# A change to a kernel

A Trainium2 kernel in raw Bass. Each change is traced through the code before it is run; then its result is given, and at the end why.

## The reference

~~~python
import numpy as np
import jax
import jax.numpy as jnp
def _softmax(x, axis=-1):
    return jax.nn.softmax(x, axis=axis)
def _gelu(x):
    return jax.nn.gelu(x, approximate=True)
def _silu(x):
    return jax.nn.silu(x)
def _sigmoid(x):
    return jax.nn.sigmoid(x)
def _layernorm(x, axis=-1, eps=1e-05):
    m = jnp.mean(x, axis=axis, keepdims=True)
    v = jnp.var(x, axis=axis, keepdims=True)
    return (x - m) / jnp.sqrt(v + eps)
def _scatter_add(tgt, idx, src, axis=0):
    return tgt.at[idx].add(src)
def _segment_sum(src, seg, n):
    return jax.ops.segment_sum(src, seg, n)
kernel_name = 'mk_gnn_preln_d2_gnn_r8_deb663'
def setup_inputs(seed: int=0):
    np.random.seed(seed)
    _w = jnp.asarray
    def _rec_inputs():
        import jax
        import jax.numpy as jnp
        _gk = jax.random.key(seed)
        x = -0.0005121 + 1.001 * jax.random.normal(jax.random.fold_in(_gk, 1), (12500, 32), jnp.float32)
        _s = jax.random.randint(jax.random.fold_in(_gk, 2), (200000,), 0, 12500, jnp.int32)
        _d = jax.random.randint(jax.random.fold_in(_gk, 3), (200000,), 0, 12500, jnp.int32)
        _loop = jnp.arange(12500, dtype=jnp.int32)
        src = jnp.concatenate([_s, _d, _loop])
        dst = jnp.concatenate([_d, _s, _loop])
        _o = jnp.argsort(dst, stable=True)
        src = src[_o]
        dst = dst[_o]
        edge_type_86 = jax.random.randint(jax.random.fold_in(_gk, 12), (412500,), 0, 86, jnp.int32)
        return (x, src, dst, edge_type_86)
    x, src, dst, edge_type_86 = _rec_inputs()
    def _L0_gnn_setup():
        import jax, jax.numpy as jnp
        import numpy as np
        N_NODES = 12500
        N_EDGES = 200000
        DIM1 = 32
        LEAKY_SLOPE = 0.01
        key = jax.random.key(seed)
        k1, k2, k3, k4 = jax.random.split(key, 4)
        h = jax.random.normal(k1, (N_NODES, DIM1), dtype=jnp.float32)
        attn_w = jax.random.normal(k2, (2 * DIM1,), dtype=jnp.float32) * (1.0 / np.sqrt(2 * DIM1))
        src = jax.random.randint(k3, (N_EDGES,), 0, N_NODES, dtype=jnp.int32)
        dst = jax.random.randint(k4, (N_EDGES,), 0, N_NODES, dtype=jnp.int32)
        return {'h': h, 'attn_w': attn_w, 'src': src, 'dst': dst}
    _L0_gnn_all = _L0_gnn_setup()
    _L0_gnn_in = {k: v for k, v in _L0_gnn_all.items() if k in ('attn_w',)}
    del _L0_gnn_all
    def _L1_gnn_setup():
        import jax, jax.numpy as jnp
        import numpy as np
        N_NODES = 6250
        N_EDGES = 100000
        INP_DIM = 32
        OUT_DIM = 32
        ATTN_DIM = 32
        NUM_RELS = 86
        NUM_BASES = 16
        GAMMA = 0.0
        key = jax.random.key(seed)
        ks = jax.random.split(key, 12)
        return {'h': jax.random.normal(ks[0], (N_NODES, INP_DIM), jnp.float32), 'weight': jax.random.normal(ks[1], (NUM_BASES, INP_DIM, OUT_DIM), jnp.float32), 'w_comp': jax.random.normal(ks[2], (NUM_RELS, NUM_BASES), jnp.float32), 'self_loop_weight': jax.random.normal(ks[3], (INP_DIM, OUT_DIM), jnp.float32), 'A1_w': jax.random.normal(ks[4], (ATTN_DIM, INP_DIM), jnp.float32), 'A1_b': jax.random.normal(ks[5], (ATTN_DIM,), jnp.float32), 'A2_w': jax.random.normal(ks[6], (ATTN_DIM, INP_DIM), jnp.float32), 'A2_b': jax.random.normal(ks[7], (ATTN_DIM,), jnp.float32), 'rel_emb': jax.random.normal(ks[8], (NUM_RELS, ATTN_DIM), jnp.float32), 'src': jax.random.randint(ks[9], (N_EDGES,), 0, N_NODES, jnp.int32), 'dst': jax.random.randint(ks[10], (N_EDGES,), 0, N_NODES, jnp.int32), 'etype': jax.random.randint(ks[11], (N_EDGES,), 0, NUM_RELS, jnp.int32)}
    _L1_gnn_all = _L1_gnn_setup()
    _L1_gnn_in = {k: v for k, v in _L1_gnn_all.items() if k in ('weight', 'w_comp', 'self_loop_weight', 'A1_w', 'A1_b', 'A2_w', 'A2_b', 'rel_emb')}
    del _L1_gnn_all
    return {'x': x, 'src': src, 'dst': dst, 'edge_type_86': edge_type_86, 'L0_gnn_attn_w': _L0_gnn_in['attn_w'], 'L1_gnn_weight': _L1_gnn_in['weight'], 'L1_gnn_w_comp': _L1_gnn_in['w_comp'], 'L1_gnn_self_loop_weight': _L1_gnn_in['self_loop_weight'], 'L1_gnn_A1_w': _L1_gnn_in['A1_w'], 'L1_gnn_A1_b': _L1_gnn_in['A1_b'], 'L1_gnn_A2_w': _L1_gnn_in['A2_w'], 'L1_gnn_A2_b': _L1_gnn_in['A2_b'], 'L1_gnn_rel_emb': _L1_gnn_in['rel_emb']}
def reference(x, src, dst, edge_type_86, L0_gnn_attn_w, L1_gnn_weight, L1_gnn_w_comp, L1_gnn_self_loop_weight, L1_gnn_A1_w, L1_gnn_A1_b, L1_gnn_A2_w, L1_gnn_A2_b, L1_gnn_rel_emb):
    import jax
    import jax.numpy as jnp
    def _L0_gnn_ref(h, attn_w, src, dst):
        import jax, jax.numpy as jnp
        import numpy as np
        N_NODES = 12500
        N_EDGES = 200000
        DIM1 = 32
        LEAKY_SLOPE = 0.01
        N, d = h.shape
        s_src = h @ attn_w[:d]
        s_dst = h @ attn_w[d:]
        e = s_src[src] + s_dst[dst]
        e = jnp.where(e >= 0, e, LEAKY_SLOPE * e)
        m = jax.ops.segment_max(e, dst, num_segments=N)
        ex = jnp.exp(e - m[dst])
        denom = jax.ops.segment_sum(ex, dst, num_segments=N)
        alpha = ex / denom[dst]
        out = jax.ops.segment_sum(h[src] * alpha[:, None], dst, num_segments=N)
        return out
    def _L1_gnn_ref(h, weight, w_comp, self_loop_weight, A1_w, A1_b, A2_w, A2_b, rel_emb, src, dst, etype):
        import jax, jax.numpy as jnp
        import numpy as np
        N_NODES = 6250
        N_EDGES = 100000
        INP_DIM = 32
        OUT_DIM = 32
        ATTN_DIM = 32
        NUM_RELS = 86
        NUM_BASES = 16
        GAMMA = 0.0
        E = src.shape[0]
        N = h.shape[0]
        x = h[src]
        y = h[dst]
        c = w_comp[etype]
        xb = jnp.einsum('ei,bio->ebo', x, weight)
        msg = jnp.einsum('eb,ebo->eo', c, xb)
        x_hat = x @ A1_w.T + A1_b
        y_hat = y @ A2_w.T + A2_b + rel_emb[etype]
        scale = jnp.sqrt(jnp.asarray(INP_DIM, h.dtype))
        a = jnp.tanh(jax.nn.relu(jnp.sum(x_hat * y_hat, axis=-1) / scale))
        a = jnp.where(a > GAMMA, a, jnp.zeros_like(a))
        nei = jax.ops.segment_sum(a[:, None] * msg, dst, num_segments=N)
        last_e = jax.ops.segment_max(jnp.arange(E, dtype=jnp.int32), dst, num_segments=N)
        last_e = jnp.clip(last_e, 0, E - 1)
        curr = h[src[last_e]] @ self_loop_weight
        in_deg = jax.ops.segment_sum(jnp.ones((E,), h.dtype), dst, num_segments=N)
        h_new = jnp.where((in_deg > 0)[:, None], nei + curr, jnp.zeros_like(nei))
        return jax.nn.relu(h_new)
    h = jnp.maximum(_layernorm(x, axis=-1), 0.0)
    x = x + _L0_gnn_ref(h, L0_gnn_attn_w, src, dst)
    h = jnp.maximum(_layernorm(x, axis=-1), 0.0)
    x = x + _L1_gnn_ref(h, L1_gnn_weight, L1_gnn_w_comp, L1_gnn_self_loop_weight, L1_gnn_A1_w, L1_gnn_A1_b, L1_gnn_A2_w, L1_gnn_A2_b, L1_gnn_rel_emb, src, dst, edge_type_86)
    return x
_drawn_inputs = setup_inputs
def setup_inputs(seed=0):
    import zlib
    import numpy as np
    out = dict(_drawn_inputs(seed))
    spreads = {}
    factors = {}
    for name, (base, spread) in spreads.items():
        noise = np.random.default_rng([zlib.crc32(name.encode()), seed]).standard_normal(out[name].shape)
        drawn = base * np.exp(spread * noise) if base else spread * noise
        out[name] = jnp.asarray(drawn.astype(out[name].dtype))
    for name, factor in factors.items():
        out[name] = (out[name] * factor).astype(out[name].dtype)
    return out
~~~

## The kernel

This version passes the check below. Parts that the changes do not touch are left out, as marked.

~~~python
from contextlib import ExitStack
import concourse.bass as bass
from concourse import mybir
fp32 = mybir.dt.float32
bf16 = mybir.dt.bfloat16
u32 = mybir.dt.uint32
ALU = mybir.AluOpType
ACT = mybir.ActivationFunctionType
AX = mybir.AxisListType
P = 128
N, D, E = 12500, 32, 412500
RELS, BASES = 86, 16
J = 98
NP = P * J
K = 62
GROUPS = 52
T = K * GROUPS
EP = P * T
EB = 512
# ... lines 20 to 48 stand in the diff
        self.engine, self.sem, self.base, self.count, self.per = engine, sem, 0, 0, None
    def done(self, ins):
        ins.then_inc(self.sem, 1)
        self.count += 1
        self.engine.wait_ge(self.sem, self.base + self.count)
    def enter(self, iteration, per):
        self.start, self.per = self.count, per
        self.base, self.count = self.start + iteration * per, 0
# ... lines 57 to 59 left out
def build(nc, x, src, dst, etype, attn_w, weight, w_comp, self_w, a1_w, a1_b, a2_w, a2_b, rel_emb, out):
# ... lines 61 to 72 left out
    table_d = dram("layer1_rows", (NP * RP, W1))
    yhat_d = dram("y_hat", (NP, D))
    z1_d = dram("y_hat_at_starts", (EP, D))
    r1_d = dram("layer1_scans", (EP, 2 * D))
    with ExitStack() as ctx:
        def sb(name, shape, dt=fp32):
            return ctx.enter_context(nc.sbuf_tensor(name, shape, dt))
# ... lines 80 to 86 stand in the diff
        yhat = agg[:, :, :].rearrange("p j c -> p (j c)")[:, 0:J * D].rearrange("p (j c) -> p j c", c=D)
        shared = sb("weights_and_zeros", [P, WC + 3 * WC // 2 + K * D // 2])
        wall = shared[0:D + 1, 0:WC]
        wlow, wa, wb = (shared[:, WC + i * WC // 2:WC + (i + 1) * WC // 2].bitcast(bf16) for i in range(3))
        wlow = wlow[0:D + 1, :]
        zeros = shared[:, WC + 3 * WC // 2:WC + 3 * WC // 2 + K * D // 2]
        wbias = sb("bias_parts", [3, CN], bf16)
# ... lines 94 to 113 left out
        idx = sb("edge_row_index", [P, NB, K], u32)
# ... lines 115 to 119 left out
        ylast = sb("last_y_hat", [P, D])
        rel_u = sb("slot_u", [P, R8], u32)
        slots = sb("slot", [P, R8])
        rel = sb("relation_of_edge", [P, 2, K1], u32)
        crow = sb("carry_row", [P, 2 * D])
# ... lines 125 to 132 stand in the diff
                n *= s
            assert at + n <= AW
            v = arena[:, at:at + n]
            if dt is not None:
                v = v.bitcast(dt)
                shape = shape[:-1] + [shape[-1] * (2 if dt == bf16 else 1)]
            if len(shape) == 2:
                v = v.rearrange("p (a b) -> p a b", b=shape[1])
            if len(shape) == 3:
                v = v.rearrange("p (a b c) -> p a b c", b=shape[1], c=shape[2])
            return v
        place_at = [0]
        def take(shape, dt=None):
            v = view(place_at[0], shape, dt)
            n = 1
            for size in shape:
                n *= size
            place_at[0] += n
            return v
        srci, eti, dsti, dstf = (view(i * T, [T], dt) for i, dt in enumerate((u32, u32, u32, None)))
        samples = view(4 * T, [NEB])
        junk = sdst_e[:, 0:T]
        blocks = view(0, [SB, EB])
        le = view(SB * EB, [SH, EB])
        par = view(4 * T + NEB, [T], u32)
        sq0 = sdst_e[:, 0:J * D].rearrange("p (j c) -> p j c", c=D)
# ... lines 159 to 165 stand in the diff
        r0t = take([D + 1, K + 1])
        x0x = take([D + 1, K + 1])
        e0 = take([K])
        el0 = take([K])
# ... lines 170 to 177 left out
        tb = view(0, [TB, RP, W1])
        place_at[0] = TB * RP * W1
        hsp = take([J + 1, P], bf16)
        hT = take([TB, P], bf16)
        centered = zeros[:, 0:JQ * D].rearrange("p (j c) -> p j c", c=D)
# ... lines 183 to 192 stand in the diff
        pr = spare[:, 0:K1 * (D + R8)].rearrange("p (k c) -> p k c", c=D + R8)
        ct1 = spare[:, K1 * (D + R8):K1 * (D + R8) + 2 * P]
        cn1 = spare[:, K1 * (D + R8) + 2 * P:K1 * (D + R8) + 3 * P]
        sums1 = view(0, [J, 2 * D])
        ps = ctx.enter_context(nc.psum_tensor("ps", [P, 8, 512], fp32))
# ... lines 198 to 201 left out
        x0b = ps[:, 5, 0:K]
        sdp = ps[:, 6, 0:K]
        neg0p, slope0 = (ps[:, 7, i * K:(i + 1) * K] for i in range(2))
# ... lines 205 to 214 stand in the diff
        s_x = sem("s_x")
        s_w = sem("s_w")
# ... lines 217 to 244 left out
        s_zero1_d = sem("s_zero1_d")
# ... lines 246 to 249 left out
        s_idx0 = [sem(f"s_idx0_{i}") for i in range(NB)]
        s_g0 = [sem(f"s_g0_{i}") for i in range(NB)]
# ... lines 252 to 258 left out
        s_r0_d = [sem(f"s_r0_d{i}") for i in range(NB)]
# ... lines 260 to 273 left out
        s_wplaced = sem("s_wplaced")
# ... lines 275 to 278 left out
        s_wrel = sem("s_wrel")
# ... lines 280 to 283 left out
        s_ev_act = sem("s_ev_act")
        s_ev_dve = sem("s_ev_dve")
        s_tb = [sem(f"s_tb{i}") for i in range(TB)]
# ... lines 287 to 290 left out
        s_idx1 = [sem(f"s_idx1_{i}") for i in range(2)]
        s_g1 = [sem(f"s_g1_{i}") for i in range(2)]
        s_g1_free = sem("s_g1_free")
        s_z1 = sem("s_z1")
        s_rel = [sem(f"s_rel{i}") for i in range(2)]
        s_lg = sem("s_lg")
        s_yl = sem("s_yl")
        s_zp = sem("s_zp")
        s_z1_used = sem("s_z1_used")
        s_scan1 = sem("s_scan1")
        s_th = sem("s_th")
        s_r1 = sem("s_r1")
        s_r1_d = [sem(f"s_r1_d{i}") for i in range(2)]
        s_r1_free = sem("s_r1_free")
        s_self = sem("s_self")
# ... lines 306 to 310 left out
        PARTS = len(ready) - 1
        part_of = [q for q in range(PARTS) for _ in range(ready[q], ready[q + 1])]
        cols = [0] + [r - 1 for r in ready[1:-1]] + [J]
        assert all(c % TB == 0 for c in cols[:-1]) and max(b - a for a, b in zip(ready, ready[1:])) <= JQ
        AHEAD = 2 * JQ
        INDEX, START = 10, 6
        halves = [slice(0, J // 2), slice(J // 2, J)]
        whole = P - 1
        cuts = [(0, 112), (112, 124), (124, 127)]
        e_rest, n_rest = E - whole * T, N - whole * J
        def edges(ap, lo, hi):
            return ap[lo * T:hi * T].rearrange("(p t) -> p t", t=T)
        def nodes(ap, lo, hi):
            return ap[lo * J:hi * J, :].rearrange("(p j) c -> p j c", j=J)
        def flat(ap):
            return ap.rearrange("p c k -> p (c k)")
        def by_edge(ap):
            return ap[:, :, 1:].rearrange("p c k -> p k c")
        def spread(ap, shape):
            return ap.unsqueeze(len(ap.shape)).to_broadcast(shape)
        block = ctx.enter_context(nc.Block())
        @block.sync
        def _(sp):
# ... lines 334 to 341 left out
            def load_edges(tile, ap, landed):
                ap = ap.bitcast(u32)
                for lo, hi in cuts:
                    sp.dma_start(tile[lo:hi, :], edges(ap, lo, hi)).then_inc(landed, 16)
                sp.dma_start(tile[whole:P, 0:e_rest],
                             ap[whole * T:E].rearrange("(p t) -> p t", p=1)).then_inc(landed, 16)
# ... lines 348 to 369 left out
            sp.dma_start(basis.rearrange("b (i o) -> b i o", o=D), weight).then_inc(s_w, 16)
            sp.dma_start(comp_t[:, :], w_comp.rearrange("r b -> b r"), allow_slow_non_contiguous=True)\
                .then_inc(s_w, 16)
            sp.dma_start(rel_t[:, :], rel_emb.rearrange("r a -> a r"), allow_slow_non_contiguous=True) \
# ... lines 374 to 382 stand in the diff
            quarter = T // 4
            for i in range(4):
                sp.dma_start(z0_d.rearrange("(p t) c -> p (t c)", t=T)[:, i * quarter:(i + 1) * quarter],
                             zeros[:, 0:quarter]).then_inc(s_zero_d, 16)
            sp.wait_ge(s_row, 1)
            sp.dma_start(row_d.rearrange("(p t) c -> p (t c)", t=T), rowi).then_inc(s_index_d, 16)
            sp.dma_start(rel_d.rearrange("(p t) c -> p (t c)", t=T), par).then_inc(s_index_d, 16)
            sp.dma_start(end_d[0:1].rearrange("(a b) -> a b", a=1), zeros[0:1, 0:1]).then_inc(s_end_d, 16)
# ... lines 391 to 396 left out
            row_c = row_d.rearrange("(p t) c -> p (t c)", t=T)
            sp.wait_ge(s_z0_d, 16 * J)
            sp.dma_start(z0, z0_d.rearrange("(p t) c -> p (t c)", t=T)).then_inc(s_z0, 16)
# ... lines 400 to 406 stand in the diff
                    sp.dma_start(to[(i + 1) * D:(i + 2) * D, :], part[0:D, :]).then_inc(s_wplaced, 16)
            sp.wait_ge(s_src_d, 16)
            z1_h = z1_d.rearrange("(p k t) c -> p k (t c)", p=P, t=K // 2)
            r0_c = r0_d.rearrange("(p t) c -> p t c", t=T)
            def store0(b, g, turn):
                sp.wait_ge(s_r0, g + 1)
                sp.dma_start(r0_c[:, bass.ds(g * K, K), :], r0).then_inc(s_r0_d[b], 16)
                sp.wait_ge(s_r0_d[b], 16 * turn)
                sp.sem_inc(s_r0_free, 1)
                sp.dma_start(z1_h[:, bass.ds(g * 2, 2), :], zeros[:, :].unsqueeze(1).to_broadcast([P, 2, K * D // 2])) \
                    .then_inc(s_zero1_d, 16)
            with sp.Fori(0, QUADS - 1) as it:
                for b in range(NB):
                    store0(b, NB * it + b, it + 1)
                    sp.dma_start(idx[:, b, :], src_c[:, bass.ds((NB * it + b + NB) * K, K)]).then_inc(s_idx0[b], 16)
            for b in range(NB):
                store0(b, GROUPS - NB + b, QUADS)
            for b in range(2):
                sp.wait_ge(s_g0[b], 16 * K * QUADS)
                sp.dma_start(idx[:, b, 0:K1], row_c[:, b * K1:(b + 1) * K1]).then_inc(s_idx1[b], 16)
            t_j = table_d.rearrange("(p j r) c -> p j (r c)", j=J, r=RP)
# ... lines 428 to 435 stand in the diff
                    store_table((u + 1) % TB, TB * it + u + 1)
                    sp.wait_ge(s_tb[u], 16 * (it + 1))
# ... lines 438 to 440 left out
            for b in range(TB):
                sp.wait_ge(s_tb[b], 16 * len(range(b, J, TB)))
            sp.sem_inc(s_tb_free, 1)
            sp.wait_ge(s_z1_d, 16 * J)
# ... lines 445 to 457 stand in the diff
            for b in range(2):
                load_rel(b, b * K1)
            with sp.Fori(0, PAIRS1 - 1) as it:
                for b in range(2):
                    sp.wait_ge(s_zp, 2 * it + b + 1)
                    load1((2 * it + b + 1) * K1)
                    sp.wait_ge(s_g1[b], 16 * K1 * (it + 1))
                    sp.dma_start(idx[:, b, 0:K1], row_c[:, bass.ds((2 * it + b + 2) * K1, K1)]) \
                        .then_inc(s_idx1[b], 16)
                    store1(b, 2 * it + b, it + 1)
# ... lines 468 to 475 stand in the diff
                at = slice(q * JQ, (q + 1) * JQ)
                for lo, hi in cuts:
# ... lines 478 to 480 left out
                if n > 0:
                    at = slice(q * JQ, q * JQ + n)
                    sp.dma_start(out[whole * J:N, :].rearrange("(p j) c -> p j c", p=1)[:, at, :],
                                 xt[whole:P, at, :]).then_inc(s_out_d, 16)
                    stores += 1
            sp.wait_ge(s_out_d, stores * 16)
            sp.wait_ge(s_zero1_d, 16 * GROUPS)
            sp.wait_ge(s_feat0_d, 16)
            sp.wait_ge(s_sdst_d, 16)
            sp.wait_ge(s_yhat_d, 16)
            sp.wait_ge(s_cfix_d, 32)
        @block.gpsimd
        def _(pool):
            def gather(tile, table, index, done):
                pool.indirect_dma_start(tile, None, table, bass.IndirectOffsetOnAxis(ap=index, axis=0)) \
                    .then_inc(done, 16)
            pool.iota(nid_u[:, :], [[1, J]], base=0, channel_multiplier=J).then_inc(s_pool_init, 1)
            pool.iota(cbase_u[:, :], [[0, 1]], base=0, channel_multiplier=T).then_inc(s_pool_init, 1)
            pool.iota(rel_u[:, :], [[1, R8]], base=0, channel_multiplier=0).then_inc(s_pool_init, 1)
# ... lines 500 to 534 left out
            with pool.Fori(1, QUADS) as it:
                for b in range(NB):
                    pool.wait_ge(s_idx0[b], 16 * it)
                    pool.wait_ge(s_g0_free, NB * it + b - 1)
# ... lines 539 to 541 left out
            def fix(rows, width, all_stored, groups, turn):
                pool.wait_ge(all_stored, groups + 1)
                gather(crow[:, 0:width], rows, cedge_u[:, 0:1], s_crow)
                pool.wait_ge(s_cfix, turn)
                pool.indirect_dma_start(rows, bass.IndirectOffsetOnAxis(ap=cedge_u[:, 0:1], axis=0),
                                        cfix[:, 0:width], None).then_inc(s_cfix_d, 16)
                pool.wait_ge(s_cfix_d, 16 * turn)
            fix(r0_d, W0, s_r0_free, GROUPS, 1)
            for j in range(AHEAD):
                gather(agg[:, j, :], r0_d, last[:, j:j + 1], s_agg0[part_of[j]])
            pool.wait_ge(s_zero1_d, 16 * GROUPS)
            for j in range(J):
                for i in range(j + AHEAD, min(j + AHEAD + 1, J)):
                    gather(agg[:, i, :], r0_d, last[:, i:i + 1], s_agg0[part_of[i]])
                pool.wait_ge(s_ev_act, 6 * j + 12)
                pool.indirect_dma_start(z1_d, bass.IndirectOffsetOnAxis(ap=scat[:, j:j + 1], axis=0),
# ... lines 558 to 560 left out
            for b in range(2):
                pool.wait_ge(s_idx1[b], 16)
                pool.wait_ge(s_g1_free, b + 1)
# ... lines 564 to 568 left out
            with pool.Fori(1, PAIRS1) as it:
                for b in range(2):
                    pool.wait_ge(s_idx1[b], 16 * (it + 1))
                    pool.wait_ge(s_g1_free, 2 * it + b + 1)
# ... lines 573 to 579 stand in the diff
        def _(act):
            for i, at in enumerate(halves):
# ... lines 582 to 587 left out
            act.activation(identb[:, :], ident[:, :], ACT.Copy).then_inc(s_identb, 1)
            act.wait_ge(s_wps, 1)
            per = 5
            for q in range(0, D, per):
                n = min(per, D - q)
# ... lines 593 to 599 stand in the diff
                b = u % 2
                act.wait_ge(s_d0, g + 1)
                act.activation(x0b, d0[:, K:2 * K], ACT.Exp)
                act.activation(x0x[:, :, 1:K + 1], d0[:, 0:K].unsqueeze(1).to_broadcast([P, D + 1, K]), ACT.Exp) \
                    .then_inc(s_x0, 1)
                if more:
                    act.activation(sdp, sdst_e[:, bass.ds((g + 1) * K, K)], ACT.Copy).then_inc(s_sdp, 1)
# ... lines 607 to 609 left out
                act.activation(r0[:, :, 0:D + 1], by_edge(r0t), ACT.Copy).then_inc(s_r0, 1)
# ... lines 611 to 624 left out
            act.sem_inc(s_ev_act, 6)
            def take_transposed(b):
                act.activation(hT[:, b, :], ps[:, 7, 0:2 * P], ACT.Copy).then_inc(s_hT, 1)
            act.wait_ge(s_tp, 1)
            take_transposed(0)
            def slot(n, b):
                act.wait_ge(s_tp, n + 2)
                act.wait_ge(s_pnode, n + 1)
                take_transposed((b + 1) % TB)
# ... lines 634 to 646 stand in the diff
            for c in range(PARTS):
# ... lines 648 to 652 left out
                with act.Fori(0, count // TB) as it:
                    for u in range(TB):
# ... lines 655 to 680 stand in the diff
            with act.Fori(0, PAIRS1 - 1) as it:
# ... lines 682 to 688 stand in the diff
            pe.wait_ge(s_kblk, 1)
            bas = basis.rearrange("b (i o) -> b i o", o=D)
            for q in range(D):
                nc.tensor.matmul(ps[0:D, q // 5, q % 5 * RELS:(q % 5 + 1) * RELS], bas[:, :, q], comp_t[:, :],
# ... lines 693 to 696 left out
            pe.wait_ge(s_wrel, 8)
# ... lines 698 to 707 left out
            pe.wait_ge(s_wplaced, 9 * 16)
# ... lines 709 to 715 left out
            pe.nop(nofuse=True).then_inc(s_pnode, 1)
            def slot(n, b):
# ... lines 718 to 720 left out
                for q in range(6):
                    if q % 2 == 0:
# ... lines 723 to 735 stand in the diff
                    .then_inc(s_pnode, 1)
# ... lines 737 to 749 left out
            nc.tensor.transpose(ps[:, 1, 0:D], cn1[0:D, :], ident[0:D, 0:D]).then_inc(s_cb, 1)
        @block.vector
        def _(v):
            order = Order(v, s_v)
# ... lines 754 to 756 left out
            v.memset(srci[:, pad:T], 0)
            v.memset(eti[:, pad:T], 0)
            v.memset(prev, -1.0)
# ... lines 760 to 768 stand in the diff
            v.tensor_copy(slots[:, :], rel_u[:, :])
# ... lines 770 to 772 left out
            def layer_norm(at, count, xc, sq, to):
                sm, wide = small[:, at], [P, count, D]
# ... lines 775 to 779 left out
                v.tensor_scalar(sm, sm, 1.0 / D, EPS, ALU.mult, ALU.add).then_inc(s_sqrt_in, 1)
# ... lines 781 to 792 left out
            for i, at in enumerate(halves):
                v.wait_ge(s_sq, i + 1)
                done(v.tensor_reduce(small[:, at], sq0[:, at, :], AX.X, ALU.add))
                v.tensor_scalar(small[:, at], small[:, at], 1.0 / D, EPS, ALU.mult, ALU.add).then_inc(s_var, 1)
# ... lines 797 to 802 left out
            v.tensor_copy(idx[:, :, :].rearrange("p b k -> p (b k)"), srci[:, 0:NB * K]).then_inc(s_idx_first, 1)
# ... lines 804 to 807 left out
            v.tensor_reduce(feat0[:, :, D + 1], sq0, AX.X, ALU.add).then_inc(s_feat0, 1)
            v.wait_ge(s_feat0, 1)
            weighted(1)
            v.tensor_reduce(small[:, :], sq0, AX.X, ALU.add).then_inc(s_sdst, 1)
            v.wait_ge(s_sdst, 1)
            v.wait_ge(s_in, 8 * 16)
            v.tensor_copy(dstf, dsti).then_inc(s_dstf, 1)
# ... lines 815 to 821 stand in the diff
            v.wait_ge(s_row, 1)
# ... lines 823 to 838 left out
            for q in range(J // SH):
                v.wait_ge(s_blk[q % 2], 16 * SH * (q // 2 + 1))
                at, half = slice(q * SH, (q + 1) * SH), q % 2 * SH
# ... lines 842 to 857 left out
            v.wait_ge(s_w, 160)
            v.wait_ge(s_wrel, 8)
# ... lines 860 to 869 left out
            v.tensor_tensor_scan(sdst_e[:, 0:T], cont[:, :], z0, y0init, ALU.mult, ALU.add).then_inc(s_sde, 1)
# ... lines 871 to 875 left out
            with v.Fori(0, QUADS) as it:
                order.enter(it, 6 * NB)
                for u in range(NB):
# ... lines 879 to 884 left out
                    v.wait_ge(s_g0[u], 16 * K * (it + 1))
# ... lines 886 to 897 left out
                    v.tensor_tensor_scan(flat(r0t), flat(x0x), flat(b0t), 0.0, ALU.mult, ALU.add).then_inc(s_scan0, 1)
# ... lines 899 to 904 left out
            v.tensor_scalar(cin[:, 2, :], thr.to_broadcast([P, F]), BIG, -BIG, ALU.mult, ALU.add).then_inc(s_cin, 1)
# ... lines 906 to 928 left out
            done(v.tensor_scalar(crow[:, 0:F], crow[:, 0:F], e1, None, ALU.mult))
            v.tensor_copy(cfix[:, F:F + 1], mnew)
            v.scalar_tensor_tensor(out=cfix[:, 0:F], in0=cnb[:, 0, :], scalar=e2, in1=crow[:, 0:F], op0=ALU.mult,
                                   op1=ALU.add).then_inc(s_cfix, 1)
            v.memset(hsp[:, J, :], 0.0)
            v.wait_ge(s_zero1_d, 16 * GROUPS)
            def finish(q):
                at, count = slice(ready[q], ready[q + 1]), ready[q + 1] - ready[q]
                wide = [P, count, D]
                xc, sq = centered[:, 0:count, :], squares[:, 0:count, :]
# ... lines 939 to 956 left out
            v.memset(one[:, 14:15], 0.0).then_inc(s_ev_dve, 3)
# ... lines 958 to 967 stand in the diff
                if 1 <= c < PARTS - 1:
                    finish(c + 1)
                count = cols[c + 1] - cols[c]
                with v.Fori(0, count // TB) as it:
                    for u in range(TB):
                        slot(cols[c] + TB * it + u, u)
                for u in range(count % TB):
# ... lines 975 to 1018 stand in the diff
            done(v.tensor_copy(ct1[0:D, :], ps[0:D, 0, 0:2 * P]))
            v.tensor_tensor_scan(cn1[0:D, 1:P], ct1[0:D, P:P + C], ct1[0:D, 0:C], 0.0, ALU.mult, ALU.add) \
# ... lines 1021 to 1025 left out
            v.scalar_tensor_tensor(out=cfix[:, 0:D], in0=cnb[:, 0, 0:D], scalar=cont[:, 0:1], in1=crow[:, 0:D],
                                   op0=ALU.mult, op1=ALU.add).then_inc(s_cfix, 1)
# ... lines 1028 to 1051 left out
~~~

## The check

Each version is built for the chip and then run in the instruction-level simulator with its race detector on. The run must end, and the outputs must be finite and agree with the reference within bounds. A version can fail by a data race, a semaphore race, a deadlock, NaN or inf, wrong values, a read of memory that it has not written, or a refusal by the build. The simulator fills memory that was never written with NaN and refuses most reads of bytes that still belong to an earlier tile.

## Change 1, to the kernel above

~~~diff
--- before.py
+++ after.py
@@ -20,29 +20,32 @@
 NEB = EP // EB
 SB = 14
 SH = SB // 2
-K1 = K // 2
+K1 = 24
 GROUPS1 = T // K1
 PAIRS1 = GROUPS1 // 2
+KT = T - GROUPS1 * K1
 NB = 4
 QUADS = GROUPS // NB
 F0 = D + 2
 W0 = D + 2
-R8 = 8
+R8 = 16
 RP = -(-RELS // R8)
 SLOTS = RP * R8
-M1 = R8 * D
-X1 = M1 + R8
-W1 = X1 + 2 * D
+X1 = R8
+M1 = X1 + 2 * D
+W1 = M1 + R8 * D
+STORED = (RP - 1) * W1 + M1 + (RELS - (RP - 1) * R8) * D
 CN = 3 * D + SLOTS
 CHUNKS = 7
 TB = 3
 JQ = J // CHUNKS
-WC = SLOTS * D + CN
+WC = RELS * D + CN
 PB = 512 // D
 BIG = 1.0e38
 FAR = 4.0e6
 SLOPE = 0.01
 EPS = 1e-5
+assert PB == R8 and GROUPS1 % 2 == 0 and 0 < KT < K1
 assert E <= EP and T * (P - 1) < E and N <= NP and EP % EB == 0 and J % SB == 0
 class Order:
     def __init__(self, engine, sem):
@@ -80,7 +83,6 @@
         def sem(name):
             return ctx.enter_context(nc.semaphore(name))
         cont = sb("same_dst_as_before", [P, T])
-        sdst_e = sb("dst_score_of_edge", [P, T])
         xt = sb("x_nodes", [P, J, D])
         h = sb("h_nodes", [P, J, D])
         agg = sb("aggregate_nodes", [P, J, W0])
@@ -125,8 +127,10 @@
         cin = sb("carry_in", [P, 3, D + 1])
         cfix = sb("carry_fixed", [P, 2 * D])
         cnb = sb("carry_back", [P, 2, D + 1])
-        AW = 25800
+        LOW = 25800
+        AW = LOW + T
         arena = sb("arena", [P, AW])
+        sdst_e = arena[:, LOW:AW]
         def view(at, shape, dt=None):
             n = 1
             for s in shape:
@@ -159,7 +163,7 @@
         rowi = eti
         z0 = view(0, [T])
         place_at[0] = 0
-        g0_from_top = view(AW - NB * K * F0, [NB, K, F0])
+        g0_from_top = view(LOW - NB * K * F0, [NB, K, F0])
         g0 = [g0_from_top[:, NB - 1 - b, :, :] for b in range(NB)]
         feat0 = agg[:, :, :].rearrange("p j c -> p (j c)")[:, 0:J * F0].rearrange("p (j c) -> p j c", c=F0)
         r0 = take([K, W0])
@@ -183,10 +187,11 @@
         squares = zeros[:, JQ * D:2 * JQ * D].rearrange("p (j c) -> p j c", c=D)
         place_at[0] = 0
         g1 = take([2, K1, W1])
-        z1 = take([K1, D])
-        r1 = take([K1, 2 * D])
-        r1t = take([D, K1 + 1])
-        contx = take([D, K1 + 1])
+        z1, r1, r1t, contx, r1t_tail, contx_tail = (
+            shared[:, at:at + n].rearrange("p (a b) -> p a b", b=b) for at, n, b in (
+                (0, K1 * D, D), (K1 * D, 2 * K1 * D, 2 * D), (3 * K1 * D, D * (K1 + 1), K1 + 1),
+                (4 * K1 * D + D, D * (K1 + 1), K1 + 1), (5 * K1 * D + 2 * D, D * (KT + 1), KT + 1),
+                (5 * K1 * D + KT * D + 3 * D, D * (KT + 1), KT + 1)))
         lg = take([K1])
         av = take([K1])
         spare = h[:, :, :].rearrange("p j c -> p (j c)")
@@ -205,10 +210,12 @@
         m0 = ps[:, 7, 2 * K:4 * K + 2].rearrange("p (a k) -> p a k", a=2)
         zp = ps[:, 0:2, :].rearrange("p b c -> p (b c)")[:, 0:D * (K1 + 1)].rearrange("p (c k) -> p c k", k=K1 + 1)
         msp = zp
+        zp_tail = ps[:, 0:2, :].rearrange("p b c -> p (b c)")[:, 0:D * (KT + 1)].rearrange(
+            "p (c k) -> p c k", k=KT + 1)
         relp = [ps[:, 4 + i, 0:K1] for i in range(2)]
         which = ps[:, 6, 0:K1 * R8].rearrange("p (k a) -> p k a", a=R8)
-        bits = [ps[:, 6, 256 + i * 32:256 + i * 32 + K1].bitcast(u32) for i in range(3)]
-        avp = ps[:, 6, 352:352 + K1]
+        bits = [ps[:, 6, K1 * R8 + i * K1:K1 * R8 + (i + 1) * K1].bitcast(u32) for i in range(4)]
+        avp = ps[:, 7, K1:2 * K1]
         th = ps[:, 7, 0:K1]
         s_in = sem("s_in")
         s_src_in = sem("s_src_in")
@@ -374,9 +381,9 @@
                 .then_inc(s_w, 16)
             sp.dma_start(a1b[:, 0:D], a1_w).then_inc(s_w, 16)
             sp.dma_start(a1b[:, D:D + 1], a1_b.rearrange("(a b) -> a b", b=1)).then_inc(s_w, 16)
-            sp.dma_start(wall[0:D, SLOTS * D + D:SLOTS * D + 2 * D], self_w).then_inc(s_w, 16)
+            sp.dma_start(wall[0:D, RELS * D + D:RELS * D + 2 * D], self_w).then_inc(s_w, 16)
             for i, (w, bias) in enumerate(((a1_w, a1_b), (a2_w, a2_b))):
-                at = SLOTS * D + 2 * i * D
+                at = RELS * D + 2 * i * D
                 sp.dma_start(wall[0:D, at:at + D], w.rearrange("o i -> i o"), allow_slow_non_contiguous=True) \
                     .then_inc(s_w, 16)
                 sp.dma_start(wall[D:D + 1, at:at + D], bias.rearrange("(a b) -> a b", a=1)).then_inc(s_w, 16)
@@ -400,7 +407,7 @@
             sp.wait_ge(s_wparts, 1)
             high, middle, low = wa, wb, wlow
             for i, part in enumerate((high, middle, low)):
-                sp.dma_start(wbias[i:i + 1, :], part[D:D + 1, SLOTS * D:WC]).then_inc(s_wplaced, 16)
+                sp.dma_start(wbias[i:i + 1, :], part[D:D + 1, RELS * D:WC]).then_inc(s_wplaced, 16)
             sp.wait_ge(s_wplaced, 48)
             for to, parts in ((wa, (middle, low, high)), (wb, (low, high, middle))):
                 for i, part in enumerate(parts):
@@ -428,8 +435,8 @@
             def store_table(b, n):
                 sp.wait_ge(s_ev_act, 6 * n + 12)
                 sp.wait_ge(s_ev_dve, 3 * n + 6)
-                sp.dma_start(t_j[:, bass.ds(n, 1), :].rearrange("p a c -> p (a c)"),
-                             tb[:, b, :, :].rearrange("p r c -> p (r c)")).then_inc(s_tb[b], 16)
+                sp.dma_start(t_j[:, bass.ds(n, 1), 0:STORED].rearrange("p a c -> p (a c)"),
+                             tb[:, b, :, :].rearrange("p r c -> p (r c)")[:, 0:STORED]).then_inc(s_tb[b], 16)
             store_table(0, 0)
             with sp.Fori(0, (J - 1) // TB) as it:
                 for u in range(TB):
@@ -445,13 +452,13 @@
             z1_c = z1_d.rearrange("(p t) c -> p t c", t=T)
             rel_c = rel_d.rearrange("(p t) c -> p (t c)", t=T)
             r1_c = r1_d.rearrange("(p t) c -> p t c", t=T)
-            def load1(at):
-                sp.dma_start(z1, z1_c[:, bass.ds(at, K1), :]).then_inc(s_z1, 16)
-            def load_rel(b, at):
-                sp.dma_start(rel[:, b, :], rel_c[:, bass.ds(at, K1)]).then_inc(s_rel[b], 16)
-            def store1(b, g, turn):
+            def load1(at, k=K1):
+                sp.dma_start(z1[:, 0:k, :], z1_c[:, bass.ds(at, k), :]).then_inc(s_z1, 16)
+            def load_rel(b, at, k=K1):
+                sp.dma_start(rel[:, b, 0:k], rel_c[:, bass.ds(at, k)]).then_inc(s_rel[b], 16)
+            def store1(b, g, turn, k=K1):
                 sp.wait_ge(s_r1, g + 1)
-                sp.dma_start(r1_c[:, bass.ds(g * K1, K1), :], r1).then_inc(s_r1_d[b], 16)
+                sp.dma_start(r1_c[:, bass.ds(g * K1, k), :], r1[:, 0:k, :]).then_inc(s_r1_d[b], 16)
                 sp.wait_ge(s_r1_d[b], 16 * turn)
                 sp.sem_inc(s_r1_free, 1)
             load1(0)
@@ -468,8 +475,14 @@
                     load_rel(b, (2 * it + b + 2) * K1)
             sp.wait_ge(s_zp, GROUPS1 - 1)
             load1((GROUPS1 - 1) * K1)
-            for b in range(2):
-                store1(b, GROUPS1 - 2 + b, PAIRS1)
+            sp.wait_ge(s_g1[0], 16 * K1 * PAIRS1)
+            sp.dma_start(idx[:, 0, 0:KT], row_c[:, GROUPS1 * K1:T]).then_inc(s_idx1[0], 16)
+            store1(0, GROUPS1 - 2, PAIRS1)
+            load_rel(0, GROUPS1 * K1, KT)
+            sp.wait_ge(s_zp, GROUPS1)
+            load1(GROUPS1 * K1, KT)
+            store1(1, GROUPS1 - 1, PAIRS1)
+            store1(0, GROUPS1, PAIRS1 + 1, KT)
             stores = 0
             for q in range(J // JQ):
                 sp.wait_ge(s_out, q + 1)
@@ -573,7 +586,11 @@
                     pool.nop(nofuse=True)
                     for k in range(K1):
                         gather(g1[:, b, k, :], table_d, idx[:, b, k:k + 1], s_g1[b])
-            fix(r1_d, 2 * D, s_r1_free, GROUPS1, 2)
+            pool.wait_ge(s_idx1[0], 16 * (PAIRS1 + 1))
+            pool.wait_ge(s_g1_free, GROUPS1 + 1)
+            for k in range(KT):
+                gather(g1[:, 0, k, :], table_d, idx[:, 0, k:k + 1], s_g1[0])
+            fix(r1_d, 2 * D, s_r1_free, GROUPS1 + 1, 2)
             for j in range(J):
                 gather(sums1[:, j, :], r1_d, last[:, j:j + 1], s_agg1[j // JQ])
         @block.scalar
@@ -593,7 +610,7 @@
                 act.activation(wall[0:D, 0:RELS * D].rearrange("i (r o) -> i o r", o=D)[:, q:q + n, :],
                                ps[0:D, q // per, 0:n * RELS].rearrange("i (o r) -> i o r", r=RELS),
                                ACT.Copy).then_inc(s_wrel, 1)
-            act.activation(wall[:, SLOTS * D + 3 * D:SLOTS * D + 3 * D + RELS], ps[0:D + 1, 6, 2 * RELS:3 * RELS], ACT.Copy).then_inc(s_wrel, 1)
+            act.activation(wall[:, RELS * D + 3 * D:RELS * D + 3 * D + RELS], ps[0:D + 1, 6, 2 * RELS:3 * RELS], ACT.Copy).then_inc(s_wrel, 1)
             act.wait_ge(s_sde, 1)
             act.activation(sdp, sdst_e[:, 0:K], ACT.Copy).then_inc(s_sdp, 1)
             def soft0(g, u, more):
@@ -634,13 +651,11 @@
                 act.wait_ge(s_tb_free, n + 1)
                 for q in (0, 2, 4):
                     act.wait_ge(s_pbank, 6 * n + q + 1)
-                    act.activation(tb[:, b, 2 * q:2 * q + 2, 0:M1],
-                                   ps[:, q, :].rearrange("p (r c) -> p r c", c=M1),
-                                   ACT.Copy).then_inc(s_ev_act, 1)
+                    act.activation(tb[:, b, q, M1:W1], ps[:, q, :], ACT.Copy).then_inc(s_ev_act, 1)
                 act.wait_ge(s_pnode, n + 2)
-                act.activation(tb[:, b, :, X1:W1], ps[:, 6, 0:2 * D].unsqueeze(1).to_broadcast([P, RP, 2 * D]),
+                act.activation(tb[:, b, :, X1:M1], ps[:, 6, 0:2 * D].unsqueeze(1).to_broadcast([P, RP, 2 * D]),
                                ACT.Copy).then_inc(s_ev_act, 1)
-                act.activation(tb[:, b, :, M1:X1], ps[:, 6, 3 * D:CN].rearrange("p (r a) -> p r a", a=R8),
+                act.activation(tb[:, b, :, 0:X1], ps[:, 6, 3 * D:CN].rearrange("p (r a) -> p r a", a=R8),
                                ACT.Copy).then_inc(s_ev_act, 1)
                 act.activation(yhat[:, bass.ds(n, 1), :].rearrange("p a c -> p (a c)"), ps[:, 6, 2 * D:3 * D],
                                ACT.Copy).then_inc(s_ev_act, 1)
@@ -655,26 +670,26 @@
                         slot(cols[c] + TB * it + u, u)
                 for u in range(count % TB):
                     slot(cols[c] + count // TB * TB + u, u)
-            def relation(b, turn):
+            def relation(b, turn, k=K1):
                 act.wait_ge(s_rel[b], 16 * turn)
-                act.activation(relp[b], rel[:, b, :], ACT.Copy)
-            def y_starts(g):
-                act.activation(contx[:, :, 1:], cont[:, bass.ds(g * K1, K1)].unsqueeze(1).to_broadcast([P, D, K1]),
+                act.activation(relp[b][:, 0:k], rel[:, b, 0:k], ACT.Copy)
+            def y_starts(g, k=K1, same=contx, y=zp):
+                act.activation(same[:, :, 1:], cont[:, bass.ds(g * K1, k)].unsqueeze(1).to_broadcast([P, D, k]),
                                ACT.Copy)
-                act.activation(zp[:, :, 0], ylast[:, :], ACT.Copy)
+                act.activation(y[:, :, 0], ylast[:, :], ACT.Copy)
                 act.wait_ge(s_z1, 16 * (g + 1))
-                act.activation(by_edge(zp), z1, ACT.Copy).then_inc(s_zp, 1)
-            def edges1(g, b, turn):
+                act.activation(by_edge(y), z1[:, 0:k, :], ACT.Copy).then_inc(s_zp, 1)
+            def edges1(g, b, turn, k=K1, scanned=r1t, k_next=K1, same=contx, y=zp):
                 act.wait_ge(s_lg, g + 1)
-                act.activation(th, lg, ACT.Tanh, scale=float(D) ** -0.5).then_inc(s_th, 1)
+                act.activation(th[:, 0:k], lg[:, 0:k], ACT.Tanh, scale=float(D) ** -0.5).then_inc(s_th, 1)
                 act.wait_ge(s_r1_free, g + 1)
-                act.activation(r1[:, :, D:2 * D], g1[:, b, :, X1 + D:W1], ACT.Copy).then_inc(s_self, 1)
+                act.activation(r1[:, 0:k, D:2 * D], g1[:, b, 0:k, X1 + D:M1], ACT.Copy).then_inc(s_self, 1)
                 if turn is not None:
-                    relation(1 - b, turn)
+                    relation(1 - b, turn, k_next)
                 act.wait_ge(s_scan1, g + 1)
                 if turn is not None:
-                    y_starts(g + 1)
-                act.activation(r1[:, :, 0:D], by_edge(r1t), ACT.Copy).then_inc(s_r1, 1)
+                    y_starts(g + 1, k_next, same, y)
+                act.activation(r1[:, 0:k, 0:D], by_edge(scanned), ACT.Copy).then_inc(s_r1, 1)
             act.wait_ge(s_yl, 1)
             relation(0, 1)
             y_starts(0)
@@ -682,7 +697,8 @@
                 edges1(2 * it, 0, it + 1)
                 edges1(2 * it + 1, 1, it + 2)
             edges1(GROUPS1 - 2, 0, PAIRS1)
-            edges1(GROUPS1 - 1, 1, None)
+            edges1(GROUPS1 - 1, 1, PAIRS1 + 1, k_next=KT, same=contx_tail, y=zp_tail)
+            edges1(GROUPS1, 0, None, KT, r1t_tail)
         @block.tensor
         def _(pe):
             pe.wait_ge(s_w, 160)
@@ -723,13 +739,13 @@
                         pe.wait_ge(s_ev_act, 6 * n + q // 2 + 1)
                     else:
                         pe.wait_ge(s_ev_dve, 3 * n + q // 2 + 1)
-                    wide = min(PB, SLOTS - q * PB) * D
+                    wide = min(PB, RELS - q * PB) * D
                     at = slice(q * 512, q * 512 + wide)
                     nc.tensor.matmul(ps[:, q, 0:wide], hT[:, b, 0:P], wa[:, at], start=True, stop=False)
                     nc.tensor.matmul(ps[:, q, 0:wide], hT[:, b, P:2 * P], wb[:, at], start=False, stop=True) \
                         .then_inc(s_pbank, 1)
                 pe.wait_ge(s_ev_act, 6 * n + 6)
-                at = slice(SLOTS * D, WC)
+                at = slice(RELS * D, WC)
                 nc.tensor.matmul(ps[:, 6, 0:CN], hT[:, b, 0:P], wa[:, at], start=True, stop=False)
                 nc.tensor.matmul(ps[:, 6, 0:CN], hT[:, b, P:2 * P], wb[:, at], start=False, stop=False)
                 nc.tensor.matmul(ps[:, 6, 0:CN], ones3[:, :], wbias[:, :], start=False, stop=True) \
@@ -760,9 +776,8 @@
             v.memset(dsti[:, pad:T], NP - 1).then_inc(s_set, 1)
             v.memset(zeros[:, :], 0.0)
             v.memset(ones3[:, :], 1.0)
-            v.memset(wall[:, RELS * D:SLOTS * D], 0.0)
-            v.memset(wall[:, SLOTS * D + 3 * D + RELS:WC], 0.0)
-            v.memset(wall[D:D + 1, SLOTS * D + D:SLOTS * D + 2 * D], 0.0)
+            v.memset(wall[:, RELS * D + 3 * D + RELS:WC], 0.0)
+            v.memset(wall[D:D + 1, RELS * D + D:RELS * D + 2 * D], 0.0)
             v.memset(wall[D:D + 1, 0:RELS * D], 0.0).then_inc(s_set, 1)
             v.memset(feat0[:, :, D:D + 1], 1.0)
             v.wait_ge(s_pool_init, 3)
@@ -815,7 +830,7 @@
             v.wait_ge(s_dstf, 1)
             v.wait_ge(s_src_d, 16)
             hrow = junk.bitcast(u32)
-            done(v.tensor_scalar(hrow, eti, 3, None, ALU.logical_shift_right))
+            done(v.tensor_scalar(hrow, eti, 4, None, ALU.logical_shift_right))
             done(v.tensor_scalar(par, eti, R8 - 1, None, ALU.bitwise_and))
             v.scalar_tensor_tensor(out=rowi, in0=srci, scalar=float(RP), in1=hrow, op0=ALU.mult, op1=ALU.add) \
                 .then_inc(s_row, 1)
@@ -958,10 +973,9 @@
             def slot(n, b):
                 v.wait_ge(s_tb_free, n + 1)
                 for q in (1, 3, 5):
-                    wide = min(PB, SLOTS - q * PB) // R8
+                    wide = min(PB, RELS - q * PB) * D
                     v.wait_ge(s_pbank, 6 * n + q + 1)
-                    v.tensor_copy(tb[:, b, 2 * q:2 * q + wide, 0:M1],
-                                  ps[:, q, 0:wide * M1].rearrange("p (r c) -> p r c", c=M1)).then_inc(s_ev_dve, 1)
+                    v.tensor_copy(tb[:, b, q, M1:M1 + wide], ps[:, q, 0:wide]).then_inc(s_ev_dve, 1)
             for c in range(PARTS):
                 if c == 1:
                     finish(1)
@@ -975,44 +989,48 @@
                     slot(cols[c] + count // TB * TB + u, u)
             v.memset(one[:, 15:16], 0.0).then_inc(s_g1_free, 2)
             v.wait_ge(s_yinit, 16)
+            v.memset(contx_tail[:, :, 0:1], 0.0)
             v.memset(contx[:, :, 0:1], 0.0).then_inc(s_yl, 1)
             v.memset(r1t[:, :, K1:K1 + 1], 0.0).then_inc(s_r1_free, 1)
             v.wait_ge(s_r1_free, 1)
             v.wait_ge(s_g1_free, 2)
+            def messages(g, b, landed, k=K1, y=zp, same=contx, scanned=r1t):
+                v.wait_ge(s_zp, g + 1)
+                v.tensor_tensor_scan(flat(y), flat(same), flat(y), 0.0, ALU.mult, ALU.add).then_inc(s_z1_used, 1)
+                v.wait_ge(s_z1_used, g + 1)
+                v.tensor_copy(ylast[:, :], y[:, :, k])
+                v.tensor_tensor(which[:, 0:k, :], spread(relp[b][:, 0:k], [P, k, R8]),
+                                slots[:, :].unsqueeze(1).to_broadcast([P, k, R8]), ALU.is_equal)
+                for i in range(3):
+                    v.tensor_scalar(bits[i][:, 0:k], rel[:, b, 0:k], R8 >> (i + 1), None, ALU.bitwise_and)
+                done(v.tensor_scalar(bits[3][:, 0:k], rel[:, b, 0:k], 1, None, ALU.bitwise_and))
+                v.wait_ge(s_g1[b], landed)
+                rows, part = g1[:, b, 0:k, :], pr[:, 0:k, :]
+                v.tensor_tensor(part[:, :, D:D + R8], rows[:, :, 0:X1], which[:, 0:k, :], ALU.mult)
+                done(v.tensor_tensor(part[:, :, 0:D], rows[:, :, X1:X1 + D], by_edge(y), ALU.mult))
+                v.tensor_reduce(lg[:, 0:k], part, AX.X, ALU.add).then_inc(s_lg, 1)
+                v.tensor_copy(y[:, :, 0], r1t[:, :, K1])
+                for i in range(4):
+                    half = (R8 >> (i + 1)) * D
+                    v.nop(nofuse=True)
+                    done(v.copy_predicated(rows[:, :, M1:M1 + half], spread(bits[i][:, 0:k], [P, k, half]),
+                                           rows[:, :, M1 + half:M1 + 2 * half]))
+                v.wait_ge(s_th, g + 1)
+                done(v.tensor_scalar(avp[:, 0:k], th[:, 0:k], 0.0, None, ALU.max))
+                v.wait_ge(s_self, g + 1)
+                v.tensor_tensor(by_edge(y), rows[:, :, M1:M1 + D], spread(avp[:, 0:k], [P, k, D]), ALU.mult) \
+                    .then_inc(s_g1_free, 1)
+                v.wait_ge(s_g1_free, g + 3)
+                v.tensor_tensor_scan(flat(scanned), flat(same), flat(y), 0.0, ALU.mult, ALU.add).then_inc(s_scan1, 1)
+                v.wait_ge(s_scan1, g + 1)
+                v.wait_ge(s_r1, g + 1)
             with v.Fori(0, PAIRS1) as it:
-                order.enter(it, 12)
+                order.enter(it, 14)
                 for b in range(2):
-                    g = 2 * it + b
-                    v.wait_ge(s_zp, g + 1)
-                    v.tensor_tensor_scan(flat(zp), flat(contx), flat(zp), 0.0, ALU.mult, ALU.add).then_inc(s_z1_used, 1)
-                    v.wait_ge(s_z1_used, g + 1)
-                    v.tensor_copy(ylast[:, :], zp[:, :, K1])
-                    v.tensor_tensor(which, spread(relp[b], [P, K1, R8]),
-                                    slots[:, :].unsqueeze(1).to_broadcast([P, K1, R8]), ALU.is_equal)
-                    v.tensor_scalar(bits[0], rel[:, b, :], 4, None, ALU.bitwise_and)
-                    v.tensor_scalar(bits[1], rel[:, b, :], 2, None, ALU.bitwise_and)
-                    done(v.tensor_scalar(bits[2], rel[:, b, :], 1, None, ALU.bitwise_and))
-                    v.wait_ge(s_g1[b], 16 * K1 * (it + 1))
-                    rows = g1[:, b, :, :]
-                    v.tensor_tensor(pr[:, :, D:D + R8], rows[:, :, M1:X1], which, ALU.mult)
-                    done(v.tensor_tensor(pr[:, :, 0:D], rows[:, :, X1:X1 + D], by_edge(zp), ALU.mult))
-                    v.tensor_reduce(lg, pr, AX.X, ALU.add).then_inc(s_lg, 1)
-                    v.tensor_copy(msp[:, :, 0], r1t[:, :, K1])
-                    for bit, half in zip(bits, (4 * D, 2 * D, D)):
-                        v.nop(nofuse=True)
-                        done(v.copy_predicated(rows[:, :, 0:half], spread(bit, [P, K1, half]),
-                                               rows[:, :, half:2 * half]))
-                    v.wait_ge(s_th, g + 1)
-                    done(v.tensor_scalar(avp, th, 0.0, None, ALU.max))
-                    v.wait_ge(s_self, g + 1)
-                    v.tensor_tensor(by_edge(msp), rows[:, :, 0:D], spread(avp, [P, K1, D]), ALU.mult) \
-                        .then_inc(s_g1_free, 1)
-                    v.wait_ge(s_g1_free, g + 3)
-                    v.tensor_tensor_scan(flat(r1t), flat(contx), flat(msp), 0.0, ALU.mult, ALU.add).then_inc(s_scan1, 1)
-                    v.wait_ge(s_scan1, g + 1)
-                    v.wait_ge(s_r1, g + 1)
+                    messages(2 * it + b, b, 16 * K1 * (it + 1))
                 order.leave(PAIRS1)
-            v.tensor_copy(cin[:, 0, 0:D], r1t[:, :, K1])
+            messages(GROUPS1, 0, 16 * (K1 * PAIRS1 + KT), KT, zp_tail, contx_tail, r1t_tail)
+            v.tensor_copy(cin[:, 0, 0:D], r1t_tail[:, :, KT])
             v.tensor_copy(cin[:, 1, 0:D], thr.to_broadcast([P, D])).then_inc(s_cin, 1)
             v.memset(cn1[0:D, 0:1], 0.0)
             v.wait_ge(s_ct, 2)
~~~

### Trace

1. Diff in order.
- Constants: K1=24, so GROUPS1=134, PAIRS1=67, KT=8. R8=16 gives RP=6, SLOTS=96, X1=16, M1=80, W1=592, STORED=3232. WC=2944, CN=192.
- `sdst_e` moves into the arena above LOW=25800. `g0` is anchored at LOW.
- `z1`, `r1`, `r1t`, `contx` and the two tails move into `shared`.
- PSUM: `zp_tail`, four `bits`, and `avp` in bank 7.
- `wall` offsets use RELS*D. The table store is cut to STORED.
- SP, Pool, ACT and DVE gain a tail group of 8. Semaphores s_idx1, s_g1, s_rel, s_z1, s_r1 and s_r1_free are touched.
- Table rows are laid out as scores, x_hat/self, messages. `wall[:, RELS*D:SLOTS*D]` loses its memset. The shift becomes 4. `messages` replaces the loop body.

2. Do the new views fit? `shared` has 2944+4416+992=8352 words. z1 is 0..768, r1 768..2304, r1t 2304..3104, contx 3104..3904, r1t_tail 3904..4192 and contx_tail 4192..4480. None overlap, and `zeros` starts at 7360. In the arena, g1 is 2*24*592=28416, then lg and av end at 28464, below 29024. The tb, hsp and hT views end at 10656+12672+384=23712, below LOW. Removing the separate `sdst_e` offsets the larger arena.

3. Can g1 overwrite live bytes? Slot 1 covers 14208..28416, so it covers hsp, hT and part of sdst_e. Pool waits `s_ev_act, 6*j+12`; at j=97 that is 594, all of ACT's work through column 97. ACT's final part there waited `s_pnode, n+2`, after the bank 6 matmuls that read hT. The gathers also wait on `s_g1_free`, raised after the DVE slots. The printed sdst_e reads belong to layer 0, before this. Closed by those waits.

4. Can contx_tail strike `wa`? wlow is 2944..4416 and wa starts at 4416, so 64 words overlap, bf16 columns 0..127, read by matmul q=0. The DVE memset follows its wait for s_pbank 6*97+6, raised after that matmul. The Trainium skill states that matmuls start and complete in program order. z1 loads into old `wall` bytes after `s_z1_d, 16*J`, which depends on the scatters. Closed.

5. PSUM. `zp` needs 32*25=800 words in banks 0 and 1; zp_tail needs 288. `which` ends at 384 in bank 6, and the four bits at 480. In bank 7, th is 0..24 and avp 24..48. ACT writes th, then increments s_th. DVE waits for it before writing avp. ACT's next th needs the next s_lg, which DVE issues after reading avp. The skill's collision rule is met by that order. relp alternates banks 4 and 5.

6. Gather counts. Pool does groups 0 and 1, then it=1..66 does 2..133. At group 133 it needs s_g1_free 134: initial 2 plus groups 0..131. The tail needs 135, which group 132 supplies, freeing slot 0. s_idx1[0] is 16 at first, 16*67 after the SP loop and 16*68 with the tail. SP first waits `s_g1[0], 16*K1*PAIRS1`, so the old index has been consumed. DVE's landed count is 16*(1608+8)=25856, exactly the gathers issued.

7. Other trips. At it=0, load1 brings in group 1 after s_zp 1. At it=30, b=1 it brings in group 62 after s_zp 62. At it=65, b=1 it brings in group 132 after s_zp 132. The code then loads 133 and the tail, so s_z1 reaches 16*135. SP stores 132 before loading the tail rel; ACT at 132 needs only s_rel[1]=16*67 and z1 at 16*134, both already issued. The tail z1 is loaded before store 133, as ACT's y_starts(134) requires. s_rel[0] ends at 16*68, s_r1_d[0] at 16*68 and s_r1_free at 1+135=136, which is `fix`'s wait. No cycle appears.

8. Order: messages calls `done` for bits[3], the product, four predicated copies and avp. That is 7, or 14 a pair, matching `order.enter(it, 14)`. The tail starts with `y[:, :, 0]` from r1t column 24, scans into r1t_tail, and cin takes column 8. The contx_tail column 0 is zeroed before s_yl. Carry is correct.

9. Layout. Relation 85 has row 5, slot 5. Bank q now holds row q because PB=R8=16. ACT writes rows 0, 2 and 4 in full; DVE writes 1 and 3 in full and 192 words of row 5. Bank 6 columns 96..192 view as 6x16, and their ten unused weights are zeroed. ACT increments s_ev_act 3+3=6 times. Values selected by bits 8, 4, 2 and 1 are correct.

10. Who writes row 5 beyond word 272? Each node has 3552 words in `table_d`. The store sends 0:3232, which is five rows of 592 plus 272. The last 320 words are absent from the only printed table store. Yet `gather(g1[:, b, k, :], table_d, ...)` moves all 592 words. With relations drawn from 86 values, relation 80..85 selects row 5 on many edges. The gather therefore reads 320 words not written in any printed line.

11. Do those words change the result? Relation 80 takes no predicated copy. Relation 84 has slot 4: the step for bit 4 moves slots 4..7 to 0..3, putting the unwritten 6 and 7 into positions 2 and 3. Bits 2 and 1 are clear, so the product uses slot 0, which is valid. The score uses words 0..16 and the x_hat/self parts words 16..80, all stored. So NaN does not reach the output arithmetic, but it lands in g1 and `copy_predicated` reads it as data. The former version stored all slots, with the unused wall columns zeroed.

12. Forecast: slots, counts, banks and values close. The certain access left is the full-row gather of unwritten DRAM. The check names a read of unwritten memory as a failure, although selection discards those values. Whether the simulator objects to an unused copied NaN is the uncertainty. By the stated check, a refusal over never-written memory is the likelier first failure; a pass remains quite possible.

Verdict before the run: it reads memory that it has not written, or goes out of bounds (chance of passing: 49 in 100).

### Result

The version produced NaN or inf.

~~~text
NonfiniteError: layer1_rows has 2560 nan elements, 3.3783783783783785% of the runs that the gather moves
~~~

## Trying a fix

Step 10 found it: `layer1_rows` is `table_d`; 2560 is 8 times its 320 unstored words, and the percentage makes 75776, or 128 runs of 592. A repair must define those words. Writing zeros there once, before the gathers, keeps the shortened `STORED` stores.

~~~diff
--- before.py
+++ after.py
@@ -251,4 +251,5 @@
         s_zero_d = sem("s_zero_d")
         s_zero1_d = sem("s_zero1_d")
+        s_unused_d = sem("s_unused_d")
         s_z0_d = sem("s_z0_d")
         s_z0 = sem("s_z0")
@@ -393,4 +394,7 @@
                              zeros[:, 0:quarter]).then_inc(s_zero_d, 16)
             sp.wait_ge(s_row, 1)
+            sp.dma_start(table_d.rearrange("(p j r) c -> p j (r c)", j=J, r=RP)[:, :, STORED:RP * W1],
+                         zeros[:, 0:RP * W1 - STORED].unsqueeze(1).to_broadcast([P, J, RP * W1 - STORED])) \
+                .then_inc(s_unused_d, 16)
             sp.dma_start(row_d.rearrange("(p t) c -> p (t c)", t=T), rowi).then_inc(s_index_d, 16)
             sp.dma_start(rel_d.rearrange("(p t) c -> p (t c)", t=T), par).then_inc(s_index_d, 16)
@@ -572,4 +576,5 @@
                     .then_inc(s_z1_d, 16)
             pool.wait_ge(s_tb_free, J + TB - 1)
+            pool.wait_ge(s_unused_d, 16)
             for b in range(2):
                 pool.wait_ge(s_idx1[b], 16)
@@ -947,4 +952,5 @@
                                    op1=ALU.add).then_inc(s_cfix, 1)
             v.memset(hsp[:, J, :], 0.0)
+            v.wait_ge(s_unused_d, 16)
             v.wait_ge(s_zero1_d, 16 * GROUPS)
             def finish(q):
~~~

The new DMA fills words 3232 to 3552 of every node, disjoint from `store_table`. Pool waits for it before the layer 1 gathers, and DVE waits before `finish` reuses `zeros` as scratch. Its own semaphore leaves every other count alone, and 320 words fit in the 992 of `zeros`. The remaining risk is a second fault in layer 1, since the first run stopped at a gather, before the tail group. A pass is likelier than not. Chance of passing: 70 in 100.

The patched version passed the check.

The run confirms the clearing DMA with its waits, and the check found no second fault behind it; on a chip it was not run. It gives every word that the gather moves a value and keeps `STORED`; by the code those words are discarded, so on a chip it would change no output and it only quiets the check. DVE's `finish` now also waits for that DMA. Pool's own wait repeats order: DVE's wait precedes `s_ev_dve`, on which PE and then `s_ev_act` depend.

## Why change 1 failed

The check fills memory never written with NaN, and the message shows that the gather tests every run it moves, used or not. Before the change `store_table` sent whole rows, and the memset of `wall[:, RELS*D:SLOTS*D]` made the unused slots zero. By the code, slots 6..15 of row 5 never reach the product, so on a chip the stray words would be discarded: only the checker objects (not run).

The trace in hindsight. Step 10 decided it: "The last 320 words are absent from the only printed table store." Step 12's doubt, "Whether the simulator objects to an unused copied NaN", is settled: it objects when the gather moves them.

Step 3 is false in "so it covers hsp": `hsp` is 10656..23328 and slot 1 starts at 14208, so slot 1 covers only part and slot 0 covers the rest. Its ordering conclusion does not depend on this. Step 11's claim that the NaN stays out of the output follows from the printed selection, but neither run tests it: the first stopped at the gather, and in the patched version those words are zeros.

To carry over. When a store is trimmed to the useful part of a padded DRAM row, compare its extent with the full row that each later gather moves, even if selection discards the rest. Check too that the waits order any clearing write before the gather.
